# A change to a kernel

A Trainium2 kernel in raw Bass. Each change is traced through the code before it is run; then its result is given, and at the end why.

## The kernel

This version passes the check below. Parts that the changes do not touch are left out, as marked.

~~~python
from contextlib import ExitStack
import concourse.bass as bass
from concourse import mybir
F32 = mybir.dt.float32
BF16 = mybir.dt.bfloat16
I32 = mybir.dt.int32
ALU = mybir.AluOpType
ACT = mybir.ActivationFunctionType
AXX = mybir.AxisListType.X
P = 128
B, L, D = 4, 1024, 128
TPB = L // P
NT = B * TPB
NH, HD = 16, 8
GH = 4
NG = NH // GH
NSTEP = B * NG
NBUF = 4
TERMS = 6
SCALE = float(HD) ** -0.5
NEG = -1.0e30
def ds(start, size):
    return bass.ds(start, size)
def wait(e, sem, value):
    if not (isinstance(value, int) and value <= 0):
        e.wait_ge(sem, value)
def alone(e, core):
    e.sem_inc(core.s_alone, 1)
def batches(e):
    yield 0
    with e.Fori(1, B) as b:
        yield b
# ... lines 33 to 40 left out
class Chain:
    def __init__(self, e, sem):
        self.e, self.sem, self.base, self.n = e, sem, 0, 0
    def __call__(self, ins):
        ins.then_inc(self.sem, 1)
        self.n += 1
        return ins
    def sync(self):
        self.e.wait_ge(self.sem, self.base + self.n)
    def at(self, base):
        self.base, self.n = base, 0
class Core:
    def __init__(self, nc, ctx, ins):
        self.nc, self.ctx, self.ins = nc, ctx, ins
        self.layer_ctx = None
        self.s_w, self.n_w = {}, {}
        self.programs = {"tensor": [], "scalar": [], "vector": [], "gpsimd": [], "sync": []}
        self.x = self.sb("x", [P, NT, D], F32)
        self.ident = self.sb("ident", [P, P], F32)
        self.ident_bf = self.sb("ident_bf", [P, P], BF16)
        self.neghalf = self.sb("neghalf", [P, TPB], F32)
        self.ps = ctx.enter_context(nc.psum_tensor("ps", [P, 8, 512], F32))
        self.s_set = self.kept_sem("constants_set")
# ... lines 64 to 67 left out
        self.prev = None
    def sb(self, name, shape, dt, ctx=None):
        return (ctx or self.layer_ctx or self.ctx).enter_context(self.nc.sbuf_tensor(name, shape, dt))
    def kept_sem(self, name):
        return self.ctx.enter_context(self.nc.semaphore(name))
    def sem(self, name):
        s = self.layer_ctx.enter_context(self.nc.semaphore(name))
        self.used.append(s)
        return s
# ... lines 77 to 97 left out
        self.prev = (self.s_clear, k + 1)
    def begin_layer(self):
        self.layer_ctx = ExitStack()
    def load(self, name, tile, key):
        if name not in self.s_w:
            self.s_w[name], self.n_w[name] = self.kept_sem(name + "_w_loaded"), 0
        sem = self.s_w[name]
        self.n_w[name] += 16
        self.add("sync", lambda e: e.dma_start(tile[:], self.ins[key]).then_inc(sem, 16))
    def dram(self, name, shape, dt):
        return self.nc.dram_tensor(name, shape, dt).ap()
    def add(self, engine, fn):
        self.programs[engine].append(fn)
class Norm:
    def __init__(self, core, name, ctx, banks, eps=1e-5):
        self.c, self.banks, self.eps = core, banks, eps
        self.stats = core.sb(name + "_stats", [P, TPB, 6], F32, ctx)
        self.mv = core.sb(name + "_mv", [P, TPB, 2], F32, ctx)
        self.rstd = core.sb(name + "_rstd", [P, TPB], F32, ctx)
        self.xn = core.sb(name + "_xn", [P, TPB, D], F32, ctx)
        self.xT = core.sb(name + "_xT", [P, L], F32, ctx)
        self.s_stats = core.sem(name + "_stats_done")
        self.s_mv = core.sem(name + "_meanvar_ready")
        self.s_eps = core.sem(name + "_eps_added")
        self.s_rstd = core.sem(name + "_rstd_ready")
        self.s_xn = core.sem(name + "_normed")
        self.s_tp = core.sem(name + "_transposed")
# ... lines 125 to 141 left out
    def gpsimd(self, e, b):
        e.wait_ge(self.s_mv, (b + 1) * TPB)
        wait(e, self.s_xn, b * TPB)
        alone(e, self.c)
        e.tensor_scalar(self.rstd[:, :], self.mv[:, :, 1], self.eps, None, ALU.add).then_inc(self.s_eps, 1)
        e.wait_ge(self.s_eps, b + 1)
        e.tensor_tensor(self.rstd[:, :], self.rstd[:, :], self.c.neghalf[:, :], ALU.pow).then_inc(self.s_rstd, 1)
    def tensor(self, e, b):
        e.wait_ge(self.s_xn, (b + 1) * TPB)
        wait(e, self.s_xT, 2 * b)
        for t in range(TPB):
            m = e.transpose(self.c.ps[:, self.banks[t // 4], (t % 4) * P:(t % 4 + 1) * P], self.xn[:, t, :], self.c.ident[:, :])
        m.then_inc(self.s_tp, 1)
    def scalar(self, e, b):
        e.wait_ge(self.s_tp, b + 1)
        for h in range(2):
            e.activation(self.xT[:, h * 512:(h + 1) * 512], self.c.ps[:, self.banks[h], :], ACT.Copy).then_inc(self.s_xT, 1)
# ... lines 159 to 161 left out
        norm = Norm(core, name, ctx, (0, 1))
# ... lines 163 to 165 left out
    prev = core.prev
# ... lines 167 to 171 left out
    s_y = core.sem(name + "_down_ready")
# ... lines 173 to 196 left out
    def scalar(e):
        e.wait_ge(*prev)
        for b in batches(e):
            wait(e, s_up, HC * b)
            norm.scalar(e, b)
            for j in range(HC):
                e.wait_ge(s_gate, HC * b + j + 1)
                wait(e, s_h, HC * b + j)
                e.activation(sil[:, :], c.ps[:, GB[0]:GB[0] + 2, :].rearrange("p a n -> p (a n)"), ACT.Silu, scale=scale).then_inc(s_sil, 1)
                e.wait_ge(s_up, HC * b + j + 1)
                e.activation(up[:, :], c.ps[:, UB[0]:UB[0] + 2, :].rearrange("p a n -> p (a n)"), ACT.Copy, scale=scale).then_inc(s_upc, 1)
# ... lines 208 to 221 left out
    def gpsimd(e):
        e.wait_ge(*prev)
        for b in batches(e):
            norm.gpsimd(e, b)
# ... lines 226 to 229 left out
    core.prev = (s_x, B)
# ... lines 231 to 234 left out
QT = TPB
class Step:
    def __init__(self, u, k):
        self.u, self.k = u, k
        self.v = k if isinstance(u, int) else u * NBUF + k
        self.rounds = k // NBUF if isinstance(u, int) else u + k // NBUF
# ... lines 241 to 251 left out
def split(e, chain, src, parts, rest, core):
    chain(e.tensor_copy(parts[0], src))
    chain.sync()
    chain(e.tensor_tensor(rest, src, parts[0], ALU.subtract))
    chain.sync()
    alone(e, core)
    chain(e.tensor_copy(parts[1], rest))
    chain.sync()
    return chain(e.tensor_tensor(parts[2], rest, parts[1], ALU.subtract))
def attention(core, name, w, bias=None, rms=None, causal=False, v_bias=None):
# ... lines 262 to 266 left out
    prev = core.prev
    qd = c.dram(name + "_q_parts_dram", [3, NSTEP, GH, HD, L], BF16)
    kd = c.dram(name + "_k_parts_dram", [3, NSTEP, GH, HD, L], BF16)
    md = c.dram(name + "_max_parts_dram", [2, 4, GH * QT, 3, 32], BF16)
    ctx = ExitStack()
    o = c.sb(name + "_o", [P, NSTEP, QT, GH * HD], F32, ctx)
    v = c.sb(name + "_v", [P, NSTEP, QT, GH * HD], F32, ctx)
    actx = ExitStack()
    norm = Norm(core, name, actx, (0, 1))
    qf = [c.sb(f"{name}_{n}_full", [P, L], F32, actx) for n in "qk"]
    rest = [c.sb(f"{name}_{n}_rest", [P, L], F32, actx) for n in "qk"]
    parts = [c.sb(f"{name}_{n}_parts", [P, 3, L], BF16, actx) for n in "qk"]
    if rms:
        sq = [c.sb(f"{name}_{n}_squares", [P, L], F32, actx) for n in "qk"]
        mean = [c.sb(f"{name}_{n}_mean", [P, L], F32, actx) for n in "qk"]
        s_ln = [c.sem(f"{name}_{n}_logarithm_ready") for n in "qk"]
        s_sq = [c.sem(f"{name}_{n}_squared") for n in "qk"]
        s_ms = [c.sem(f"{name}_{n}_sums_ready") for n in "qk"]
        s_mean = [c.sem(f"{name}_{n}_mean_copied") for n in "qk"]
        s_rs = [c.sem(f"{name}_{n}_rsqrt_ready") for n in "qk"]
        s_qn = [c.sem(f"{name}_{n}_rmsnormed") for n in "qk"]
    actx.close()
    s_proj = [c.sem(f"{name}_{n}_projected") for n in "qkv"]
    s_qf = [c.sem(f"{name}_{n}_copied") for n in "qk"]
    s_v = c.sem(name + "_v_copied")
    s_split = [c.sem(f"{name}_{n}_split") for n in "qk"]
    s_pw = [c.sem(f"{name}_{n}_parts_written") for n in "qk"]
# ... lines 294 to 368 left out
        src = rest[n] if rms else qf[n]
# ... lines 370 to 382 left out
        ch = [Chain(e, s_split[0]), Chain(e, s_split[1])]
# ... lines 384 to 395 left out
        ch = Chain(e, s_split[1])
# ... lines 397 to 405 left out
    qs = c.sb(name + "_q_stack", [P, NBUF, GH, L], BF16, bctx)
    ks = c.sb(name + "_k_stack", [P, NBUF, GH, L], BF16, bctx)
    pr = c.sb(name + "_probs", [P, 2, GH, L], F32, bctx)
    vs = c.sb(name + "_v_stage", [P, 2, QT, GH, 32], F32, bctx)
    acc = c.sb(name + "_acc", [P, L], F32, bctx)
    mx = c.sb(name + "_max_pieces", [P, GH, QT, 2], F32, bctx)
    nm = c.sb(name + "_negmax", [P, GH * QT], F32, bctx)
    nmt = c.sb(name + "_negmax_t", [P, 32], F32, bctx)
    nmr = c.sb(name + "_negmax_rest", [P, 32], F32, bctx)
    nmp = c.sb(name + "_negmax_parts", [P, 3, 32], BF16, bctx)
    rec = c.sb(name + "_recip", [P, QT, GH], F32, bctx)
    bctx.close()
    s_ld = [c.sem(f"{name}_qk_loaded{i}") for i in range(NBUF)]
# ... lines 419 to 421 left out
    s_pv = c.sem(name + "_pv_done")
    s_acc = c.sem(name + "_acc_copied")
    s_ot = c.sem(name + "_outputs_transposed")
    s_on = c.sem(name + "_outputs_normed")
    s_s = c.sem(name + "_scores_ready")
    s_mx = c.sem(name + "_max_taken")
    s_mch = c.sem(name + "_max_steps")
    s_mw = c.sem(name + "_max_written")
    s_mr = c.sem(name + "_max_rows_ready")
    s_vs = c.sem(name + "_v_staged")
    s_rec = c.sem(name + "_recip_ready")
# ... lines 433 to 439 left out
    for qt in range(QT):
# ... lines 441 to 450 left out
        j, qt, half, k0, k1 = pieces[n]
# ... lines 452 to 465 left out
        kt, j = n // GH, n % GH
# ... lines 467 to 480 left out
    def pv_tensor(e, s, kt, par, halves=(0, 1)):
# ... lines 482 to 487 left out
        for half in halves:
# ... lines 489 to 504 left out
        done = 0
# ... lines 506 to 538 left out
        j, qt, half, k0, k1 = pieces[n]
# ... lines 540 to 556 left out
        src = c.ps[:, 6:8, :].rearrange("p a (t j d) -> p (a t) j d", t=4, j=GH)
# ... lines 558 to 576 left out
    def load(e, s):
        buf = s.k % NBUF
        for dst, src, order in ((qs, qd, Q_PARTS), (ks, kd, K_PARTS)):
            for i, p in enumerate(order):
                e.dma_start(dst[i * HD:(i + 1) * HD, buf, :, :], src[p, ds(s.v, 1)].rearrange("a j d t -> d (a j) t")).then_inc(s_ld[buf], 16)
        if alibi:
            e.dma_start(ks[ROWS:ROWS + BIAS_ROWS, buf, :, :], c.ins["bias_k"][ds(s.v, 1)].rearrange("a r j t -> (a r) j t")).then_inc(s_ld[buf], 16)
    def max_rows(e, s):
        half = s.k % 2
        e.wait_ge(s_mch, MCH * (s.v + 1))
        alone(e, c)
        wait(e, s_mr, 48 * (s.v - 1) if not isinstance(s.v, int) or s.v > 1 else 0)
        alone(e, c)
        e.dma_start(md[half].rearrange("i c r u -> (i c) r u"), nmp[:, :, :]).then_inc(s_mw, 16)
        e.wait_ge(s_mw, 16 * (s.v + 1))
        alone(e, c)
        for r in range(3):
            e.dma_start(qs[KMAX + r:KMAX + r + 1, s.k % NBUF, :, :].rearrange("r j (t i u) -> r (j t) i u", t=QT, i=4),
                        md[half, :, :, r:r + 1, :].rearrange("i c r u -> r c i u")).then_inc(s_mr, 16)
# ... lines 596 to 615 left out
    def attn_vector(e):
        chain = Chain(e, s_mch)
# ... lines 618 to 641 left out
    def attn_sync(e):
# ... lines 643 to 646 left out
        for buf in range(NBUF):
            e.dma_start(ks[KMAX:KEXP, buf, :, :], c.ins["ones3"]).then_inc(s_row, 16)
            if alibi:
                e.dma_start(qs[ROWS:KMAX, buf, :, :], c.ins["bias_q"]).then_inc(s_row, 16)
            else:
                e.dma_start(qs[ROWS:KMAX, buf, :, :], c.ins["zero_rows"]).then_inc(s_row, 16)
                e.dma_start(ks[ROWS:KMAX, buf, :, :], c.ins["zero_rows"]).then_inc(s_row, 16)
# ... lines 654 to 669 left out
    core.add("tensor", attn_tensor)
    core.add("scalar", attn_scalar)
    core.add("vector", attn_vector)
# ... lines 673 to 678 stand in the diff
        on = c.sb(name + "_o_batch", [P, QT, NG, GH * HD], F32, ctx)
        oT = c.sb(name + "_oT", [P, L], F32, ctx)
    octx.close()
    s_on = c.sem(name + "_o_staged")
    s_tp = c.sem(name + "_oT_transposed")
    s_oT = c.sem(name + "_oT_ready")
    s_y = c.sem(name + "_projected_out")
    s_x = c.sem(name + "_residual_ready")
    def gpsimd(e):
        e.wait_ge(*o_ready)
        for b in batches(e):
            wait(e, s_tp, b)
            alone(e, c)
            e.tensor_copy(on[:, :, :, :].rearrange("p t g d -> p g t d"), o[:, ds(b * NG, NG), :, :]).then_inc(s_on, 1)
    def tensor(e):
        e.wait_ge(*o_ready)
        for b in batches(e):
            e.wait_ge(s_on, b + 1)
            wait(e, s_oT, 2 * b)
            for t in range(QT):
                m = e.transpose(c.ps[:, t // 4, (t % 4) * P:(t % 4 + 1) * P], on[:, t, :, :].rearrange("p g d -> p (g d)"), c.ident[:, :])
            m.then_inc(s_tp, 1)
            e.wait_ge(s_oT, 2 * (b + 1))
            wait(e, s_x, b)
            for t in range(QT):
                m = e.matmul(c.ps[:, 2 + t // 4, (t % 4) * P:(t % 4 + 1) * P], oT[:, t * P:(t + 1) * P], wo, start=True, stop=True)
            m.then_inc(s_y, 1)
    def scalar(e):
        e.wait_ge(*o_ready)
        for b in batches(e):
            e.wait_ge(s_tp, b + 1)
            wait(e, s_y, b)
            alone(e, c)
            for k in range(2):
                e.activation(oT[:, k * 512:(k + 1) * 512], c.ps[:, k, :], ACT.Copy).then_inc(s_oT, 1)
    def vector(e):
        e.wait_ge(*o_ready)
        for b in batches(e):
            e.wait_ge(s_y, b + 1)
            xb = c.x[:, ds(b * TPB, TPB), :].rearrange("p t d -> p (t d)")
            e.scalar_tensor_tensor(out=xb, in0=c.ps[:, 2:4, :].rearrange("p a n -> p (a n)"), scalar=1.0,
                                   in1=xb, op0=ALU.mult, op1=ALU.add).then_inc(s_x, 1)
    for n, f in (("gpsimd", gpsimd), ("tensor", tensor), ("scalar", scalar), ("vector", vector)):
        core.add(n, f)
    core.prev = (s_x, B)
# ... lines 724 to 728 left out
def attn_alibi(core, name):
    w = load_weights(core, name, "w_alibi")
    core.mask_q = core.sb("mask_q", [P, P], BF16)
    core.mask_k = core.sb("mask_k", [P, P], BF16)
    core.load(name, core.mask_q, "mask_q")
    core.load(name, core.mask_k, "mask_k")
    ctx, o, ready, _ = attention(core, name, w, causal=True)
    out_proj(core, name, o, ready, ctx, w[:, 3 * P:4 * P])
# ... lines 737 to 744 stand in the diff
    w2 = core.sb(name + "_w2", [P, NE, NF, D], F32)
# ... lines 746 to 753 stand in the diff
        a = a.astype(np.float64)
        out = []
        for _ in range(3):
            p = a.astype(np.float32).astype(bf)
            out.append(p)
            a = a - p.astype(np.float64)
        return out
# ... lines 761 to 767 stand in the diff
    r["mask_q"] = np.where(q[None, :] > q[:, None], NEG, 0.0).astype(bf)
    r["mask_k"] = np.ascontiguousarray(r["mask_q"].T)
    ratio = 2.0 ** (-8.0 / NH)
    slope = np.array([np.float32(ratio ** (i + 1)) for i in range(NH)], np.float64) / SCALE
# ... lines 772 to 774 left out
    rows = np.zeros((NH, 9, L))
# ... lines 776 to 779 left out
DH, DK = 4, 32
CS = 32
# ... lines 782 to 796 left out
DW_ROWS = DW_HM + DH
DM_UP, DM_IN, DM_ID, DM_BD, DM_M = 0, P, 2 * P, 3 * P, 4 * P
DM_C = DM_M + (NLV + 1) * P
def delta(core, name):
# ... lines 801 to 806 left out
    s_w, n_w = core.s_w[name], core.n_w[name]
    prev = core.prev
    H4 = lambda ap, n=P: ap.unsqueeze(1).to_broadcast([P, DH, n])
    with ExitStack() as ctx:
        norm = Norm(core, name, ctx, (0, 1))
        sb = lambda n, shape, dt=F32: c.sb(f"{name}_{n}", shape, dt, ctx)
# ... lines 813 to 816 left out
        sq = sb("squares", [P, 2, L])
# ... lines 818 to 837 left out
        ks = sb("state_step", [P, P])
        ut = sb("u_of_tile", [P, 2, P])
        scr = fl
        mean = sb("branch_means", [P, 4 * 32])
# ... lines 842 to 844 left out
        rows = sb("gate_rows", [P, 64])
        half = sb("neghalf", [P, 32])
        h1 = km[:, 0:2, :]
    S = lambda n: c.sem(f"{name}_{n}")
    s_pj, s_pjc, s_bt = S("projected"), S("projection_copied"), S("beta_ready")
    s_v, s_cv, s_act, s_sq, s_ss, s_ri = S("vector_steps"), S("conv_ready"), S("conv_activated"), S("squares_ready"), S("sums_ready"), S("inverse_norms_ready")
# ... lines 851 to 853 left out
    s_y, s_ym, s_z, s_uw, s_uwc, s_wt, s_wtc = S("ax_ready"), S("ax_masked"), S("xax_ready"), S("uw_ready"), S("uw_copied"), S("w_transposed"), S("wT_copied")
# ... lines 855 to 863 left out
    R = lambda i, n: w[:, DW_ROWS + i:DW_ROWS + i + n]
# ... lines 865 to 1154 left out
        ch = Chain(e, s_v)
# ... lines 1156 to 1252 left out
            def slot(i, s):
                v = st[:, :, :, :].rearrange("p t h (k s) -> p t h k s", s=4)[:, :, :, 2 * i:2 * i + 2, s]
                return v.rearrange("p t h k -> p k (t h)")
# ... lines 1256 to 1320 left out
    def gpsimd(e):
        e.wait_ge(*prev)
        e.wait_ge(s_w, n_w)
        e.memset(half[:, :], -0.5).then_inc(s_hf, 1)
        e.wait_ge(s_hf, 1)
        def rest(b):
            start(e, b)
            e.wait_ge(s_vp, b + 1)
            alone(e, c)
            pool_taps(e, b)
            e.wait_ge(s_ms, b + 1)
            e.tensor_tensor(mean[:, 64:96], mean[:, 32:64], half[:, :], ALU.pow).then_inc(s_rr, 1)
        one_ahead(e, lambda b: norm.gpsimd(e, b), rest)
# ... lines 1334 to 1336 left out
    core.prev = (s_res, B)
# ... lines 1338 to 1342 left out
    w1 = m("W1")
# ... lines 1344 to 1346 left out
    rows = np.concatenate([m("b2"), m("base_bias").reshape(-1), m("log_temp"), m("conv_residual_logit"), np.tile(m("rms_w"), DH)])
# ... lines 1348 to 1356 left out
    full = [(chunk & (i[:, None] < i[None, :])).astype(one), (chunk & (i[:, None] <= i[None, :])).astype(one), np.eye(P, dtype=one), chunk.astype(one)]
# ... lines 1358 to 1362 left out
SI = SH * SP
TAPS = 7
NC_ = TPB
# ... lines 1366 to 1370 left out
MW_ROWS = MW_FD + 2 * SH
MW_N = MW_ROWS + 20 + SI
def mamba(core, name):
# ... lines 1374 to 1377 left out
    s_w, n_w = core.s_w[name], core.n_w[name]
    prev = core.prev
    with ExitStack() as ctx:
        norm = Norm(core, name, ctx, (0, 1))
        sb = lambda n, shape, dt=F32: c.sb(f"{name}_{n}", shape, dt, ctx)
# ... lines 1383 to 1567 left out
    def vector(e):
# ... lines 1569 to 1577 left out
        def rest(b):
# ... lines 1579 to 1615 left out
            for n, (i, d) in enumerate(order):
                ch = chunk(i, d)
# ... lines 1618 to 1646 left out
            xb = c.x[:, ds(b * TPB, TPB), :].rearrange("p t d -> p (t d)")
# ... lines 1648 to 1651 left out
    def gpsimd(e):
        e.wait_ge(*prev)
        e.wait_ge(s_w, n_w)
        def rest(b):
            start(e, b)
            e.wait_ge(s_a, b + 1)
            for n, (i, d) in enumerate(order):
                ch = chunk(i, d)
# ... lines 1660 to 1665 left out
            for n, (i, d) in enumerate(order):
                ch = chunk(i, d)
# ... lines 1668 to 1682 left out
            e.tensor_tensor(ri[:, :], ri[:, :], c.neghalf[:, :], ALU.pow).then_inc(s_ri, 1)
# ... lines 1684 to 1687 left out
def layout_mamba(f, r, np):
# ... lines 1689 to 1695 left out
    wo = m("W_out").T
# ... lines 1697 to 1700 left out
    rows = np.concatenate([m("dt_bias"), m("dt_bias"), m("A_log"), m("A_log"), m("Dp"), m("norm_w")])
    cols += [np.broadcast_to(rows, (P, rows.size))]
    r["w_mamba"] = np.ascontiguousarray(np.concatenate(cols, 1))
    i = np.arange(P)
# ... lines 1705 to 1718 stand in the diff
        hid = c.sb(name + "_hidden", [P, 2, NF, L], F32, ctx)
        ff = c.sb(name + "_ff", [P, TPB, D], F32, ctx)
        weighed = c.sb(name + "_router_products", [P, TPB, D], F32, ctx)
        st = c.sb(name + "_stats2", [P, TPB, 6], F32, ctx)
        mv = c.sb(name + "_mv2", [P, TPB, 2], F32, ctx)
        rs = c.sb(name + "_rstd2", [P, TPB], F32, ctx)
        key = c.sb(name + "_key", [P, TPB], F32, ctx)
        kr = c.sb(name + "_key_rounded", [P, TPB], F32, ctx)
        ki = c.sb(name + "_key_int", [P, TPB], I32, ctx)
# ... lines 1728 to 1747 stand in the diff
                e.tensor_scalar(rs[:, :], mv[:, :, 1], 1e-5, None, ALU.add).then_inc(s_epsd, 1)
                e.wait_ge(s_epsd, 2 * b + k + 1)
# ... lines 1750 to 1761 stand in the diff
            for t in range(QT):
                m = e.matmul(c.ps[:, 2 + t // 4, (t % 4) * P:(t % 4 + 1) * P], oT[:, t * P:(t + 1) * P], wo, start=True, stop=True)
            m.then_inc(s_y, 1)
            e.wait_ge(s_x1, b + 1)
            for t in range(TPB):
# ... lines 1767 to 1772 stand in the diff
                        u = NF * x + j
                        wait(e, s_hr, NE * NF * b + u - 1)
# ... lines 1775 to 1777 left out
                if x > 0:
# ... lines 1779 to 1781 left out
                    for t in range(TPB):
                        for j in range(NF):
                            m = e.matmul(c.ps[:, 2 * (y % 2) + t // 4, (t % 4) * P:(t % 4 + 1) * P], hid[:, y % 2, j, t * P:(t + 1) * P], w2[:, y, j, :],
                                         start=(j == 0), stop=(j == NF - 1))
# ... lines 1786 to 1792 stand in the diff
            for k in range(2):
                e.activation(oT[:, k * 512:(k + 1) * 512], c.ps[:, k, :], ACT.Copy).then_inc(s_oT, 1)
# ... lines 1795 to 1797 left out
            for k in range(2):
                e.activation(x1T[:, k * 512:(k + 1) * 512], c.ps[:, k, :], ACT.Copy).then_inc(s_x1T, 1)
            for x in range(NE):
                for j in range(NF):
# ... lines 1802 to 1807 left out
                    e.activation(hid[:, x % 2, j, :], c.ps[:, bank:bank + 2, :].rearrange("p a n -> p (a n)"), ACT.Relu, bias=b1[:, u:u + 1]).then_inc(s_hr, 1)
    def tiled(row):
        return rows[:, row:row + 1, :].to_broadcast([P, TPB, D])
# ... lines 1811 to 1817 stand in the diff
                chain.sync()
            def layer_norm(src, k):
                for t in range(TPB):
# ... lines 1821 to 1827 left out
                e.wait_ge(s_rs, 2 * b + k + 1)
# ... lines 1829 to 1832 left out
            e.wait_ge(s_y, b + 1)
            e.wait_ge(norm.s_xn, TPB * (b + 1))
# ... lines 1835 to 1872 left out
            xb = c.x[:, ds(b * TPB, TPB), :].rearrange("p t d -> p (t d)")
            e.tensor_tensor(xb, xb, ff[:, :, :].rearrange("p t d -> p (t d)"), ALU.add).then_inc(s_x, 1)
# ... lines 1875 to 1877 left out
        core.add(n, f)
    core.prev = (s_x, B)
def layout_moe(f, r, np):
# ... lines 1881 to 1887 stand in the diff
    r["moe_rows"] = np.ascontiguousarray(np.broadcast_to(np.stack(rows)[None], (P, len(rows), D)))
LAYER_BUILDERS = {'alibi': attn_alibi, 'rmsattn': attn_rms, 'moeattn': attn_moe, 'delta': delta, 'mamba': mamba, 'moe': moe}
LAYOUTS = (layout_attn, layout_delta, layout_mamba, layout_moe, )
LAYERS = ("alibi", "ffn0", "delta", "ffn1", "mamba", "moeattn0", "rmsattn", "moeattn1")
def program(nc, ins, out):
    import numpy as np
    with ExitStack() as ctx:
# ... lines 1895 to 1897 left out
        s_set = core.s_set
# ... lines 1899 to 1903 left out
        def sync_start(e):
            e.dma_start(core.x[:, :, :], ins["x"]).then_inc(s_x, 16)
            e.dma_start(core.ident[:, :], ins["ident"]).then_inc(s_const, 16)
            e.dma_start(wint[:, :], ins["w_int"]).then_inc(s_wi, 16)
        def vector_start(e):
            e.wait_ge(s_const, 16)
            e.tensor_copy(core.ident_bf[:, :], core.ident[:, :]).then_inc(s_set, 1)
# ... lines 1911 to 1930 left out
        prev = core.prev
# ... lines 1932 to 1939 left out
        def _(e):
# ... lines 1941 to 1943 left out
        def _(e):
# ... lines 1945 to 1947 left out
        def _(e):
# ... lines 1949 to 1951 left out
        def _(e):
# ... lines 1953 to 1955 left out
        def _(e):
# ... lines 1957 to 1969 left out
def kernel(**inputs):
# ... lines 1971 to 1975 left out
    feed, ins = {}, {}
    for name, a in arrays.items():
        feed["in_" + name] = a
        ins[name] = nc.dram_tensor("in_" + name, a.shape, mybir.dt.from_np(a.dtype), kind="ExternalInput").ap()
# ... lines 1980 to 1983 left out
~~~

## The check

Each version is built for the chip and then run in the instruction-level simulator with its race detector on. The run must end, and the outputs must be finite and agree with the reference within bounds. A version can fail by a data race, a semaphore race, a deadlock, NaN or inf, wrong values, a read of memory that it has not written, or a refusal by the build. The simulator fills memory that was never written with NaN and refuses most reads of bytes that still belong to an earlier tile.

## Change 1, to the kernel above

~~~diff
--- before.py
+++ after.py
@@ -673,6 +673,440 @@
     core.add("gpsimd", attn_gpsimd)
     core.add("sync", attn_sync)
     return ctx, o, (s_on, NSTEP), s_acc
+PAIR_Q = (0, 1, 2, 0, 1, 0)
+PAIR_K = (0, 0, 0, 1, 1, 2)
+PK, PE_K = 48, 51
+RQ, RK, RP = 3, 3, 6
+LEAD = 28
+UPS = 32
+UPB = UPS * NG
+HSTEP = 16
+NU = NSTEP * UPS
+NHALF = NU // HSTEP
+class Ring:
+    def __init__(self, slots):
+        self.slots, self.at, self.n = slots, {}, 0
+    def put(self, key):
+        self.at[key] = self.n
+        self.n += 1
+    def slot(self, key):
+        return self.at[key] % self.slots
+    def done(self, key):
+        return self.at[key] + 1
+    def free(self, key):
+        return self.at[key] + 1 - self.slots
+class Events:
+    def __init__(self, sides, tail):
+        self.rows = []
+        self.e, self.m = Ring(2), Ring(3)
+        for u in range(-LEAD, NU + tail):
+            for kind, b in sides(u):
+                self.add(kind, b)
+            self.add("unit", u)
+    def add(self, kind, n):
+        self.rows.append((kind, n))
+        if kind in ("xT", "q", "k", "v", "q_sums", "k_sums", "oT"):
+            self.e.put((kind, n))
+        elif kind == "y":
+            self.m.put((kind, n, 0))
+            self.m.put((kind, n, 1))
+        elif kind == "unit":
+            u = n
+            if 0 <= u < NU:
+                self.e.put(("unit", u))
+            if 0 <= u + LEAD < NU:
+                self.m.put(("unit", u + LEAD, 0))
+                self.m.put(("unit", u + LEAD, 1))
+            i = ended_half(u)
+            if i is not None:
+                self.m.put(("out", i))
+def ended_half(u):
+    i = (u - 19) // HSTEP
+    return i if (u - 19) % HSTEP == 0 and 0 <= i < NHALF else None
+def copied_half(u):
+    i = (u - 17) // HSTEP
+    return i if (u - 17) % HSTEP == 0 and 0 <= i < NHALF else None
+def pair_attention(core, name, w, o, bias=None, rms=None, wo=None):
+    c = core
+    prev = core.prev
+    qd = c.dram(name + "_q_terms_dram", [NSTEP, 2, TERMS, 16, L], BF16)
+    kd = c.dram(name + "_k_terms_dram", [NSTEP, 2, TERMS, 16, L], BF16)
+    md = c.dram(name + "_max_parts_dram", [2, 16, 3, 4, 32], BF16)
+    ctx = ExitStack()
+    sb = lambda n, shape, dt=F32: c.sb(f"{name}_{n}", shape, dt, ctx)
+    stats, mv = sb("stats", [P, TPB, 6]), sb("mv", [P, TPB, 2])
+    rstd = sb("rstd", [P, TPB])
+    xn, xT = sb("xn", [P, TPB, D]), sb("xT", [P, L])
+    full = [sb(n + "_full", [P, L]) for n in "qk"]
+    rest = sb("split_rest", [P, L])
+    parts = [sb(n + "_parts", [P, 3, L], BF16) for n in "qk"]
+    if rms:
+        sq = [sb(n + "_squares", [P, L]) for n in "qk"]
+        mean = [sb(n + "_mean", [P, L]) for n in "qk"]
+        eps = sb("eps", [P, 1])
+    v = sb("v", [P, 2, TPB, NH, 16])
+    qs = sb("q_stack", [P, RQ, 2, L], BF16)
+    ks = sb("k_stack", [P, RK, 2, L], BF16)
+    pr = sb("probs", [P, RP, 2, 512])
+    acc = sb("acc", [P, 2, 512])
+    mx = sb("max_pieces", [P, 2, 16, 2])
+    nm = sb("negmax", [P, 2, 32])
+    nmt = sb("negmax_t", [P, 2, 32])
+    nmr = sb("negmax_rest", [P, 32])
+    nmp = sb("negmax_parts", [P, 2, 3, 32], BF16)
+    rec = sb("recip", [P, 4, GH])
+    if wo is not None:
+        oT = sb("oT", [P, L])
+    ctx.close()
+    S = lambda n: c.sem(f"{name}_{n}")
+    s_set, s_zero, s_ones = S("buffers_set"), S("v_cleared"), S("ones_loaded")
+    s_stats, s_mv, s_eps, s_rstd, s_xn = S("stats_done"), S("meanvar_ready"), S("eps_added"), S("rstd_ready"), S("normed")
+    s_ef, s_ed = S("exp_banks_full"), S("exp_banks_done")
+    s_mf, s_md = S("max_banks_full"), S("max_banks_done")
+    s_pv, s_acc, s_rec = S("pv_done"), S("acc_copied"), S("recip_ready")
+    s_nm, s_nmt, s_mch, s_mw = S("negmax_ready"), S("negmax_transposed"), S("max_split_steps"), S("max_written")
+    s_mr = [S(f"max_rows_ready{i}") for i in range(2)]
+    s_ld = [S(f"stacks_loaded{i}") for i in range(RQ)]
+    s_ch, s_pw = [S(n + "_split_steps") for n in "qk"], [S(n + "_parts_written") for n in "qk"]
+    if rms:
+        s_sq, s_rs = [S(n + "_squared") for n in "qk"], S("rsqrt_ready")
+    loaded = (c.s_w[name], c.n_w[name])
+    NSPLIT = 5 if rms else 4
+    NSET = 3 + (rms is not None)
+    PROJ = [("norm", 2), ("xn", 4), ("xT", 14), ("q", 18), ("k", 21), ("v", 24)]
+    if rms:
+        PROJ += [("q_sums", 27), ("k_sums", 29), ("rsqrt", 30)]
+    PROJ += [(f"split{k}", 33 + k) for k in range(2 * NSPLIT)] + [("store", 46)]
+    OUT = [("oT", 6), ("y", 10)] if wo is not None else []
+    def sides(u):
+        for kind, at in PROJ:
+            if u == -LEAD:
+                yield kind, 0
+            elif u > 0 and u % UPB == at and u // UPB + 1 < B:
+                yield kind, u // UPB + 1
+        for kind, at in OUT:
+            if u >= UPB and u % UPB == at:
+                yield kind, u // UPB - 1
+    ev = Events(sides, 20 if wo is None else 24)
+    E, M = ev.e, ev.m
+    def ebank(key):
+        return 2 * E.slot(key)
+    def eflat(key):
+        return c.ps[:, ebank(key):ebank(key) + 2, :].rearrange("p a n -> p (a n)")
+    def mbank(key):
+        return 4 + M.slot(key)
+    def place(u):
+        s, i = u // UPS, u // HSTEP
+        return s, s % RQ, i % 2, u % HSTEP // 2, u % 2
+    def tensor(e):
+        e.wait_ge(*prev)
+        e.wait_ge(*loaded)
+        e.wait_ge(s_set, NSET)
+        def take_e(key):
+            wait(e, s_ed, E.free(key))
+        def take_m(key):
+            wait(e, s_md, M.free(key))
+        def unit(u):
+            m = u + LEAD
+            if 0 <= u < NU:
+                s, buf, half, kt, pair = place(u)
+                if u % HSTEP == 0:
+                    i = u // HSTEP
+                    e.wait_ge(s_mr[i % 2], 64 * (i // 2 + 1))
+                key = ("unit", u)
+                take_e(key)
+                for r in range(2):
+                    R = slice(64 * r, 64 * r + PE_K)
+                    ins = e.matmul(c.ps[:, ebank(key) + r, :], ks[R, buf, pair, kt * P:(kt + 1) * P], qs[R, buf, pair, half * 512:half * 512 + 512], start=True, stop=True)
+                ins.then_inc(s_ef, 1)
+            if 0 <= m < NU:
+                s, buf, half, n, pair = place(m)
+                qt, kh = half * 4 + n // 2, n % 2
+                if m % UPS == 0:
+                    e.wait_ge(s_ld[buf], 64 * (s // RQ + 1))
+                for r in range(2):
+                    R = slice(64 * r, 64 * r + PK)
+                    key = ("unit", m, r)
+                    take_m(key)
+                    e.matmul(c.ps[:, mbank(key), :], qs[R, buf, pair, qt * P:(qt + 1) * P], ks[R, buf, pair, kh * 512:kh * 512 + 512], start=True, stop=True).then_inc(s_mf, 1)
+            if u % 2 and 0 <= u - 3 < NU:
+                pv(u - 3)
+            i = ended_half(u)
+            if i is not None:
+                key = ("out", i)
+                e.wait_ge(s_acc, i + 1)
+                take_m(key)
+                for t in range(4):
+                    ins = e.transpose(c.ps[:, mbank(key), t * P:(t + 1) * P], acc[:, i % 2, t * P:(t + 1) * P], c.ident[:, :])
+                ins.then_inc(s_mf, 1)
+        def pv(u):
+            s, buf, half, kt, pair = place(u)
+            b, g = s // NG, s % NG
+            e.wait_ge(s_ed, E.done(("unit", u + 1)))
+            if kt == 0:
+                wait(e, s_acc, u // HSTEP)
+                e.wait_ge(s_ed, E.done(("v", b)))
+            for j in range(GH):
+                ins = e.matmul(c.ps[32 * j:32 * j + 16, 7, :], v[:, b % 2, kt, GH * g + j, :], pr[:, (u + j // 2) % RP, j % 2, :],
+                               start=(kt == 0), stop=(kt == TPB - 1), skip_group_check=True)
+            ins.then_inc(s_pv, 1)
+        def transposes(key, src):
+            take_e(key)
+            for t in range(TPB):
+                ins = e.transpose(c.ps[:, ebank(key) + t // 4, (t % 4) * P:(t % 4 + 1) * P], src(t), c.ident[:, :])
+            ins.then_inc(s_ef, 1)
+        def wide(key, weights, src):
+            take_e(key)
+            for k in range(2):
+                ins = e.matmul(c.ps[:, ebank(key) + k, :], weights, src[:, k * 512:(k + 1) * 512], start=True, stop=True)
+            ins.then_inc(s_ef, 1)
+        for kind, n in ev.rows:
+            if kind == "unit":
+                unit(n)
+            elif kind == "xT":
+                e.wait_ge(s_xn, TPB * (n + 1))
+                transposes((kind, n), lambda t: xn[:, t, :])
+            elif kind in ("q", "k"):
+                i = "qk".index(kind)
+                e.wait_ge(s_ed, E.done(("xT", n)))
+                wide((kind, n), w[:, i * P:(i + 1) * P], xT)
+            elif kind == "v":
+                take_e((kind, n))
+                for t in range(TPB):
+                    ins = e.matmul(c.ps[:, ebank((kind, n)) + t // 4, (t % 4) * P:(t % 4 + 1) * P], xT[:, t * P:(t + 1) * P], w[:, 2 * P:3 * P], start=True, stop=True)
+                ins.then_inc(s_ef, 1)
+            elif kind in ("q_sums", "k_sums"):
+                i = "qk".index(kind[0])
+                e.wait_ge(s_sq[i], n + 1)
+                wide((kind, n), c.head_ones, sq[i])
+            elif kind == "oT":
+                e.wait_ge(s_md, M.done(("out", 2 * NG * (n + 1) - 1)))
+                transposes((kind, n), lambda t: o[:, n, t, :])
+            elif kind == "y":
+                e.wait_ge(s_ed, E.done(("oT", n)))
+                for k in range(2):
+                    key = (kind, n, k)
+                    take_m(key)
+                    for t in range(4):
+                        T = slice((4 * k + t) * P, (4 * k + t + 1) * P)
+                        ins = e.matmul(c.ps[:, mbank(key), t * P:(t + 1) * P], oT[:, T], wo, start=True, stop=True)
+                    ins.then_inc(s_mf, 1)
+    def scalar(e):
+        e.wait_ge(*prev)
+        e.wait_ge(*loaded)
+        e.wait_ge(s_set, NSET)
+        def unit(u):
+            if 0 <= u < NU:
+                e.wait_ge(s_ef, E.done(("unit", u)))
+                wait(e, s_pv, (u - RP) // 2 + 1)
+                e.activation(pr[:, u % RP, :, :].rearrange("p a n -> p (a n)"), eflat(("unit", u)), ACT.Exp, scale=SCALE).then_inc(s_ed, 1)
+            i = copied_half(u)
+            if i is not None:
+                e.wait_ge(s_pv, 8 * (i + 1))
+                if i >= 2:
+                    e.wait_ge(s_mf, M.done(("out", i - 2)))
+                e.activation(acc[:, i % 2, :], c.ps[:, 7, :], ACT.Copy).then_inc(s_acc, 1)
+        for kind, n in ev.rows:
+            if kind == "unit":
+                unit(n)
+            elif kind == "xT":
+                e.wait_ge(s_ef, E.done((kind, n)))
+                e.activation(xT[:, :], eflat((kind, n)), ACT.Copy).then_inc(s_ed, 1)
+            elif kind in ("q", "k"):
+                i = "qk".index(kind)
+                e.wait_ge(s_ef, E.done((kind, n)))
+                wait(e, s_ch[i], NSPLIT * n)
+                if rms:
+                    e.activation(sq[i][:, :], eflat((kind, n)), ACT.Square).then_inc(s_sq[i], 1)
+                    e.activation(full[i][:, :], eflat((kind, n)), ACT.Copy, scale=rms[0][:, i:i + 1]).then_inc(s_ed, 1)
+                else:
+                    e.activation(full[i][:, :], eflat((kind, n)), ACT.Identity, bias=bias[:, i:i + 1]).then_inc(s_ed, 1)
+            elif kind == "v":
+                e.wait_ge(s_ef, E.done((kind, n)))
+                if n >= 2:
+                    e.wait_ge(s_pv, 64 * (n - 1))
+                e.activation(v[:, n % 2, :, :, 0:HD], eflat((kind, n)).rearrange("p (t h d) -> p t h d", t=TPB, d=HD), ACT.Copy).then_inc(s_ed, 1)
+            elif kind in ("q_sums", "k_sums"):
+                i = "qk".index(kind[0])
+                e.wait_ge(s_ef, E.done((kind, n)))
+                wait(e, s_ch[i], NSPLIT * (n - 1) + 1)
+                e.activation(mean[i][:, :], eflat((kind, n)), ACT.Ln, scale=1.0 / HD, bias=eps[:, 0:1]).then_inc(s_ed, 1)
+            elif kind == "rsqrt":
+                for i in range(2):
+                    e.wait_ge(s_ed, E.done(("qk"[i] + "_sums", n)))
+                    e.activation(mean[i][:, :], mean[i][:, :], ACT.Exp, scale=-0.5).then_inc(s_rs, 1)
+            elif kind == "oT":
+                e.wait_ge(s_ef, E.done((kind, n)))
+                if n:
+                    e.wait_ge(s_mf, M.done(("y", n - 1, 1)))
+                e.activation(oT[:, :], eflat((kind, n)), ACT.Copy).then_inc(s_ed, 1)
+    def vector(e):
+        e.wait_ge(*prev)
+        e.wait_ge(*loaded)
+        e.memset(c.ps[:, 7, :], 0.0).then_inc(s_set, 1)
+        e.memset(nm[:, :, :], 0.0).then_inc(s_set, 1)
+        e.wait_ge(s_set, NSET)
+        def negate(j):
+            e.wait_ge(s_md, M.done(("unit", HSTEP * j + HSTEP - 1, 1)))
+            wait(e, s_nmt, j - 1)
+            e.tensor_reduce(nm[:, j % 2, 0:16], mx[:, j % 2, :, :], AXX, ALU.max, negate=True).then_inc(s_nm, 1)
+        def turn(j):
+            e.wait_ge(s_nm, j + 1)
+            wait(e, s_mch, NSPLIT * (j - 1))
+            e.transpose(nmt[:, j % 2, :], nm[:, j % 2, :]).then_inc(s_nmt, 1)
+        def unit(u):
+            m = u + LEAD
+            j = m // HSTEP - 1
+            if 0 <= m < NU:
+                s, buf, half, n, pair = place(m)
+                for r in range(2):
+                    key = ("unit", m, r)
+                    e.wait_ge(s_mf, M.done(key))
+                    if n == 0 and pair == 0 and r == 0:
+                        wait(e, s_nm, m // HSTEP - 1)
+                    e.tensor_reduce(mx[:, m // HSTEP % 2, 8 * r + 4 * pair + n // 2, n % 2:n % 2 + 1], c.ps[:, mbank(key), :], AXX, ALU.max).then_inc(s_md, 1)
+            if 0 <= j < NHALF and m % HSTEP == 0:
+                negate(j)
+            if 0 <= j < NHALF and m % HSTEP == 1:
+                turn(j)
+            i = ended_half(u)
+            if i is not None:
+                key = ("out", i)
+                e.wait_ge(s_mf, M.done(key))
+                if i:
+                    e.wait_ge(s_md, M.done(("out", i - 1)))
+                src = c.ps[:, mbank(key), :].rearrange("p (t j d) -> p t j d", t=4, j=GH)
+                e.reciprocal(rec[:, :, :], src[:, :, :, HD]).then_inc(s_rec, 1)
+                e.wait_ge(s_rec, i + 1)
+                b, g, half = i // 8, i % 8 // 2, i % 2
+                dst = o[:, b, 4 * half:4 * half + 4, 32 * g:32 * g + 32].rearrange("p t (j d) -> p t j d", j=GH)
+                e.tensor_tensor(dst, src[:, :, :, 0:HD], rec[:, :, :].unsqueeze(3).to_broadcast([P, 4, GH, HD]), ALU.mult).then_inc(s_md, 1)
+        for kind, n in ev.rows:
+            if kind == "unit":
+                unit(n)
+            elif kind == "norm":
+                for t in range(TPB):
+                    e.bn_stats(stats[:, t, :], c.x[:, n * TPB + t, :]).then_inc(s_stats, 1)
+                e.wait_ge(s_stats, (n + 1) * TPB)
+                wait(e, s_xn, TPB * n)
+                for t in range(TPB):
+                    e.bn_aggr(mv[:, t, :], stats[:, t, :]).then_inc(s_mv, 1)
+            elif kind == "y":
+                for k in range(2):
+                    key = (kind, n, k)
+                    e.wait_ge(s_mf, M.done(key))
+                    xb = c.x[:, n * TPB + 4 * k:n * TPB + 4 * k + 4, :].rearrange("p t d -> p (t d)")
+                    e.scalar_tensor_tensor(out=xb, in0=c.ps[:, mbank(key), :], scalar=1.0, in1=xb, op0=ALU.mult, op1=ALU.add).then_inc(s_md, 1)
+    def gpsimd(e):
+        e.wait_ge(*prev)
+        e.memset(v[:, :, :, :, :], 0.0).then_inc(s_zero, 1)
+        e.wait_ge(s_zero, 1)
+        ch = [Chain(e, s_ch[0]), Chain(e, s_ch[1])]
+        cm = Chain(e, s_mch)
+        def max_split(j):
+            e.wait_ge(s_nmt, j + 1)
+            if j >= 2:
+                e.wait_ge(s_mw, 64 * (j - 1))
+            cm.at(NSPLIT * j)
+            split(e, cm, nmt[:, j % 2, :], [nmp[:, j % 2, i, :] for i in range(3)], nmr[:, :], c)
+        def split_step(n, i, k):
+            src, chain = full[i][:, :], ch[i]
+            part = [parts[i][:, r, :] for r in range(3)]
+            if k == 0:
+                chain.at(NSPLIT * n)
+                e.wait_ge(s_ed, E.done(("qk"[i], n)))
+                if rms:
+                    e.wait_ge(s_rs, 2 * n + i + 1)
+                    chain(e.tensor_tensor(src, src, mean[i][:, :], ALU.mult))
+                    return
+            k -= NSPLIT - 4
+            chain.sync()
+            if k == 0:
+                wait(e, s_pw[i], 96 * n)
+                chain(e.tensor_copy(part[0], src))
+            elif k == 1:
+                if i:
+                    e.wait_ge(s_ch[0], NSPLIT * (n + 1))
+                elif n:
+                    e.wait_ge(s_ch[1], NSPLIT * n)
+                chain(e.tensor_tensor(rest[:, :], src, part[0], ALU.subtract))
+            elif k == 2:
+                chain(e.tensor_copy(part[1], rest[:, :]))
+            else:
+                chain(e.tensor_tensor(part[2], rest[:, :], part[1], ALU.subtract))
+        e.memset(v[:, :, :, :, HD:HD + 1], 1.0).then_inc(s_set, 1)
+        if rms:
+            e.memset(eps[:, :], rms[1]).then_inc(s_set, 1)
+        e.wait_ge(s_set, NSET)
+        for kind, n in ev.rows:
+            if kind == "unit":
+                m = n + LEAD
+                if m % HSTEP == 1 and 0 <= m // HSTEP - 1 < NHALF:
+                    max_split(m // HSTEP - 1)
+            elif kind == "norm":
+                e.wait_ge(s_mv, (n + 1) * TPB)
+                e.tensor_scalar(rstd[:, :], mv[:, :, 1], 1e-5, None, ALU.add).then_inc(s_eps, 1)
+                e.wait_ge(s_eps, n + 1)
+                e.tensor_tensor(rstd[:, :], rstd[:, :], c.neghalf[:, :], ALU.pow).then_inc(s_rstd, 1)
+            elif kind == "xn":
+                e.wait_ge(s_rstd, n + 1)
+                if n:
+                    e.wait_ge(s_ef, E.done(("xT", n - 1)))
+                for t in range(TPB):
+                    e.tensor_scalar(xn[:, t, :], c.x[:, n * TPB + t, :], mv[:, t, 0:1], rstd[:, t:t + 1], ALU.subtract, ALU.mult).then_inc(s_xn, 1)
+            elif kind.startswith("split"):
+                split_step(n, int(kind[5:]) // NSPLIT, int(kind[5:]) % NSPLIT)
+    def sync(e):
+        e.wait_ge(*prev)
+        for buf in range(RK):
+            for r in range(2):
+                e.dma_start(ks[64 * r + PK:64 * r + PE_K, buf, :, :], c.ins["ones3"][:, 0:2, :]).then_inc(s_ones, 16)
+        e.wait_ge(s_ones, 96)
+        def load(s):
+            buf, b = s % RQ, s // NG
+            if s >= RQ:
+                e.wait_ge(s_ef, E.done(("unit", UPS * (s - RQ) + UPS - 1)))
+            for i in range(2):
+                e.wait_ge(s_pw[i], 96 * (b + 1))
+            for r in range(2):
+                for dst, src in ((qs, qd), (ks, kd)):
+                    e.dma_start(dst[64 * r:64 * r + PK, buf, :, :], src[s, r].rearrange("i (d a) t -> (i d) a t", a=2)).then_inc(s_ld[buf], 16)
+        def max_rows(j):
+            buf, half, par = j // 2 % RQ, j % 2, j % 2
+            e.wait_ge(s_mch, NSPLIT * (j + 1))
+            if j >= 2:
+                e.wait_ge(s_mr[par], 64 * (j // 2))
+            for i in range(4):
+                e.dma_start(md[par, :, :, i], nmp[32 * i:32 * i + 16, par, :, :]).then_inc(s_mw, 16)
+            e.wait_ge(s_mw, 64 * (j + 1))
+            for r in range(2):
+                for pair in range(2):
+                    k = 8 * r + 4 * pair
+                    e.dma_start(qs[64 * r + PK:64 * r + PE_K, buf, pair, half * 512:half * 512 + 512].rearrange("r (t q) -> r t q", t=4),
+                                md[par, k:k + 4].rearrange("t r i u -> r t (i u)")).then_inc(s_mr[par], 16)
+        for kind, n in ev.rows:
+            if kind == "unit":
+                m = n + LEAD
+                if m % HSTEP == 1 and 0 <= m // HSTEP - 1 < NHALF:
+                    max_rows(m // HSTEP - 1)
+                if n == -LEAD:
+                    for s in range(RQ):
+                        load(s)
+                if n > 0 and n % UPS == 1 and n // UPS + RQ - 1 < NSTEP:
+                    load(n // UPS + RQ - 1)
+            elif kind == "store":
+                for i, (dst, order) in enumerate(((qd, PAIR_Q), (kd, PAIR_K))):
+                    e.wait_ge(s_ch[i], NSPLIT * (n + 1))
+                    for k, p in enumerate(order):
+                        e.dma_start(dst[n * NG:(n + 1) * NG, :, k].rearrange("g r m t -> (g r) m t"), parts[i][:, p, :]).then_inc(s_pw[i], 16)
+    core.add("tensor", tensor)
+    core.add("scalar", scalar)
+    core.add("vector", vector)
+    core.add("gpsimd", gpsimd)
+    core.add("sync", sync)
+    if wo is not None:
+        core.prev = (s_md, M.done(("y", B - 1, 1)))
+    return s_md, M.done(("out", NHALF - 1))
 def out_proj(core, name, o, o_ready, octx, wo):
     c = core
     with ExitStack() as ctx:
@@ -737,8 +1171,8 @@
 def attn_rms(core, name):
     w = load_weights(core, name, "w_rms")
     core.head_ones = w[:, 4 * P:5 * P]
-    ctx, o, ready, _ = attention(core, name, w, rms=(w[:, 5 * P:5 * P + 2], 1.1920929e-07))
-    out_proj(core, name, o, ready, ctx, w[:, 3 * P:4 * P])
+    o = core.sb(name + "_o", [P, B, TPB, D], F32)
+    pair_attention(core, name, w, o, rms=(w[:, 5 * P:5 * P + 2], 1.1920929e-07), wo=w[:, 3 * P:4 * P])
 def attn_moe(core, name):
     w = load_weights(core, name, "w_moe")
     w1 = core.sb(name + "_w1", [P, NE, NF * P], F32)
@@ -746,8 +1180,11 @@
     rows = core.sb(name + "_rows", [P, 7 + NE, D], F32)
     for tile, key in ((w1, "moe_w1"), (w2, "moe_w2"), (rows, "moe_rows")):
         core.load(name, tile, key)
-    ctx, o, ready, _ = attention(core, name, w, bias=w[:, 4 * P:4 * P + 2], v_bias=rows[:, VB, :])
-    moe(core, name, o, ready, ctx, w, w1, w2, rows)
+    o = core.sb(name + "_o", [P, B, TPB, D], F32)
+    ready = pair_attention(core, name, w, o, bias=w[:, 4 * P:4 * P + 2])
+    moe(core, name, o, ready, w, w1, w2, rows)
+def pair_order(np):
+    return np.arange(D).reshape(NG, 2, 2, HD).transpose(0, 2, 3, 1).reshape(D)
 def layout_attn(f, r, np):
     bf = mybir.dt.np(BF16)
     def parts(a):
@@ -761,7 +1198,9 @@
     r["w_alibi"] = np.concatenate([f("L0_attn_a_" + n + "_w") for n in "qkvo"], 1)
     ones = np.kron(np.eye(NH), np.ones((HD, HD))).astype(np.float32)
     col = lambda n: np.tile(f(n), NH)[:, None]
-    r["w_rms"] = np.concatenate([f("L1_attn_b_W" + n).T for n in "qkvo"] + [ones, col("L1_attn_b_qn_w"), col("L1_attn_b_kn_w")], 1)
+    turn = pair_order(np)
+    wq, wk, wv, wo = [f("L1_attn_b_W" + n).T for n in "qkvo"]
+    r["w_rms"] = np.concatenate([wq[:, turn], wk[:, turn], wv, wo, ones[turn][:, turn], col("L1_attn_b_qn_w")[turn], col("L1_attn_b_kn_w")[turn]], 1)
     r["zero_rows"] = np.zeros((17, GH, L), bf)
     r["ones3"] = np.ones((3, GH, L), bf)
     q = np.arange(P)
@@ -1705,14 +2144,13 @@
     r["triangles"] = np.ascontiguousarray(np.stack([i[:, None] < i[None, :], i[:, None] > i[None, :], np.ones((P, P), bool)], 1).astype(np.float32))
 NE, NF = 4, 4
 VB, OB, G1, B1, G2, B2, RW = range(7)
-def moe(core, name, o, o_ready, octx, w, w1, w2, rows):
+def moe(core, name, o, o_ready, w, w1, w2, rows):
     c = core
     wo = w[:, 3 * P:4 * P]
     b1 = w[:, 4 * P + 2:4 * P + 2 + NE * NF]
     rb = w[:, 4 * P + 18:4 * P + 19]
     with ExitStack() as ctx:
         norm = Norm(core, name + "_post", ctx, (0, 1))
-        on = c.sb(name + "_o_batch", [P, QT, NG, GH * HD], F32, ctx)
         oT = c.sb(name + "_oT", [P, L], F32, ctx)
         x1 = c.sb(name + "_x1", [P, TPB, D], F32, ctx)
         x1T = c.sb(name + "_x1T", [P, L], F32, ctx)
@@ -1728,20 +2166,16 @@
         kg = c.sb(name + "_key_above", [P, TPB], F32, ctx)
         kq = c.sb(name + "_key_quarter", [P, TPB], F32, ctx)
         mask = c.sb(name + "_mask", [P, NE, TPB], F32, ctx)
-    octx.close()
     S = lambda n: c.sem(f"{name}_{n}")
-    s_on, s_tp, s_oT, s_y = S("o_staged"), S("oT_transposed"), S("oT_ready"), S("projected_out")
+    s_ob, s_tp, s_oT, s_y = S("out_bias_ready"), S("oT_transposed"), S("oT_ready"), S("projected_out")
     s_dv, s_var, s_rs, s_epsd = S("vector_steps"), S("variances_ready"), S("rstd2_ready"), S("eps2_added")
     s_x1, s_x1t, s_x1T = S("x1_ready"), S("x1_transposed"), S("x1T_ready")
     s_h, s_hr, s_e, s_ea, s_x = S("hidden_ready"), S("hidden_activated"), S("expert_out_ready"), S("expert_out_added"), S("residual_ready")
     DV = 118
     def gpsimd(e):
         e.wait_ge(*o_ready)
-        for b in batches(e):
+        for b in range(B):
             norm.gpsimd(e, b)
-            wait(e, s_tp, b)
-            alone(e, c)
-            e.tensor_copy(on[:, :, :, :].rearrange("p t g d -> p g t d"), o[:, ds(b * NG, NG), :, :]).then_inc(s_on, 1)
             for k in range(2):
                 e.wait_ge(s_var, 2 * b + k + 1)
                 alone(e, c)
@@ -1750,12 +2184,12 @@
                 e.tensor_tensor(rs[:, :], rs[:, :], c.neghalf[:, :], ALU.pow).then_inc(s_rs, 1)
     def tensor(e):
         e.wait_ge(*o_ready)
-        for b in batches(e):
-            e.wait_ge(s_on, b + 1)
+        e.matmul(c.ps[:, 4, 0:P], w[:, 4 * P + 19:5 * P + 19], wo, start=True, stop=True).then_inc(s_ob, 1)
+        for b in range(B):
             wait(e, s_oT, 2 * b)
             wait(e, s_x1T, 2 * b)
             for t in range(QT):
-                m = e.transpose(c.ps[:, t // 4, (t % 4) * P:(t % 4 + 1) * P], on[:, t, :, :].rearrange("p g d -> p (g d)"), c.ident[:, :])
+                m = e.transpose(c.ps[:, t // 4, (t % 4) * P:(t % 4 + 1) * P], o[:, b, t, :], c.ident[:, :])
             m.then_inc(s_tp, 1)
             e.wait_ge(s_oT, 2 * (b + 1))
             wait(e, s_ea, NE * b)
@@ -1767,6 +2201,7 @@
                 m = e.transpose(c.ps[:, t // 4, (t % 4) * P:(t % 4 + 1) * P], x1[:, t, :], c.ident[:, :])
             m.then_inc(s_x1t, 1)
             e.wait_ge(s_x1T, 2 * (b + 1))
+            e.wait_ge(s_ob, 2)
             for x in range(NE + 1):
                 if x < NE:
                     for j in range(NF):
@@ -1786,7 +2221,7 @@
                     m.then_inc(s_e, 1)
     def scalar(e):
         e.wait_ge(*o_ready)
-        for b in batches(e):
+        for b in range(B):
             e.wait_ge(s_tp, b + 1)
             wait(e, s_y, b)
             alone(e, c)
@@ -1811,7 +2246,10 @@
     def vector(e):
         e.wait_ge(*o_ready)
         chain = Chain(e, s_dv)
-        for b in batches(e):
+        e.wait_ge(s_ob, 1)
+        e.tensor_tensor(rows[:, OB, :], rows[:, OB, :], c.ps[:, 4, 0:P], ALU.add).then_inc(s_ob, 1)
+        e.wait_ge(s_ob, 2)
+        for b in range(B):
             chain.at(DV * b)
             def step(ins):
                 chain(ins)
@@ -1881,7 +2319,9 @@
     m = lambda n: f("L1_ffn_" + n)
     col = lambda a: a.reshape(-1, 1)
     b1 = m("b1").reshape(NE * NF, P).T
-    r["w_moe"] = np.concatenate([m("Wq"), m("Wk"), m("Wv"), m("Wo"), col(m("bq")), col(m("bk")), b1, np.broadcast_to(m("router_b"), (P, 1))], 1)
+    turn = pair_order(np)
+    r["w_moe"] = np.concatenate([m("Wq")[:, turn], m("Wk")[:, turn], m("Wv"), m("Wo"), col(m("bq")[turn]), col(m("bk")[turn]), b1,
+                                 np.broadcast_to(m("router_b"), (P, 1)), np.broadcast_to(col(m("bv")), (P, P))], 1)
     r["moe_w1"] = np.ascontiguousarray(m("W1").transpose(1, 0, 2))
     r["moe_w2"] = np.ascontiguousarray(m("W2").reshape(NE, NF, P, D).transpose(2, 0, 1, 3))
     rows = [m("bv"), m("bo"), m("ln1_g"), m("ln1_b"), m("ln2_g"), m("ln2_b"), m("router_w")[:, 0]] + list(m("b2"))
~~~

### Trace

1. Hunks in order.
- Hunk 1 adds `pair_attention`: rings `E` (PSUM banks 0-3), `M` (banks 4-6), PV in bank 7, DRAM `qd`, `kd`, `md`, stacks `qs`/`ks` of 3 slots, and semaphores `s_ef/s_ed`, `s_mf/s_md`, `s_mch`, `s_mw`, `s_mr`, `s_ld`, `s_pw`, `s_ch`.
- Hunks 2-3: `attn_rms` and `attn_moe` call it; `o` becomes `[P, B, TPB, D]`; `pair_order` is added.
- Hunk 4: `w_rms` columns are permuted by `turn`.
- Hunks 5-9: `moe` drops `on`, `s_on` and `octx`; loops are unrolled with `range(B)`; an out-bias matmul goes into bank 4 with `s_ob`.
- Hunk 10: `w_moe` gains 128 columns of broadcast `bv` and permuted q/k.

2. Constants. NSTEP = 16, UPS = 32, NU = 512, HSTEP = 16, NHALF = 32, LEAD = 28. `NSPLIT = 5 if rms else 4`. The layers in order are alibi, ffn0, delta, ffn1, mamba, moeattn0 (no rms), rmsattn (rms), moeattn1.

3. Do the ring counts match the increments? For a unit row, `Events.add` puts the E key, then two M keys for u+28, then "out". The tensor engine issues `s_ef` once per exp unit, `s_mf` twice per max unit, then once for "out". Vector gives `s_md` in the same order: two reductions, then the `tensor_tensor` for "out". Scalar gives `s_ed` for xT, q, k, v, sums, units and oT in row order. `Ring.free` is at+1-slots, so with E of 2 slots the third key waits for the first. The counts agree.

4. PV and probs. `pv(u-3)` runs at odd u, so u=3 gives pv(0), which waits for `E.done(("unit", 1))`. Exp of unit 6 writes slot 0 and waits `s_pv >= (6-6)//2+1 = 1`, the pv that read units 0 and 1. `copied_half` gives i=0 at u=17, needing `s_pv >= 8`; pv(14) at u=17 is the eighth. pv(16) at u=19 then waits `s_acc >= 1`. Bank 7 is therefore read before it is restarted. The last half, i=31, is copied at u=513 and ended at u=515, within NU plus the tail of 20 or 24.

5. Stack loading. `load` issues 2 x 2 DMAs per step, 64 per slot, and the tensor wait is `64 * (s // RQ + 1)`. A slot is refilled after `E.done(("unit", UPS*(s-RQ)+UPS-1))`, the last reader. Load of step 4 (n=65) needs batch 1 parts, stored at u=46, ahead of it in the sync rows. `s_pw` rises by 6 x 16 = 96 per store, as the wait says.

6. Max rows without rms (moeattn0). `max_split(j)` does `cm.at(NSPLIT * j)` and calls `split`. The body of `split` has four chain calls: `tensor_copy(parts[0])`, a subtract, `tensor_copy(parts[1])`, a subtract. With NSPLIT = 4, after j=0 `s_mch` is 4, and `max_rows(0)` waits `NSPLIT * 1 = 4`. For j=1 the base is 4, the first sync waits 5, and the count is 5 after the copy. At j=31 the end value is 128. These are consistent.

7. The same with rms (rmsattn). Is `NSPLIT` = 5 right for `s_mch`? The fifth step belongs to `split_step`, where `k == 0` under `if rms:` adds the multiplication by `mean`; that chain is on `s_ch[i]` and counts five per batch: multiply, copy, subtract, copy, subtract. `max_split` has no such extra step: it calls the same `split` with its four increments. No other line in the function increments `s_mch`.

8. Run by hand in rmsattn. At unit row n=-11, m=17 and `max_split(0)` runs: base 0, syncs at 1, 2, 3, final value 4. On the sync queue the same row runs `max_rows(0)`: `e.wait_ge(s_mch, NSPLIT * (j + 1))` waits for 5. The semaphore holds 4.

9. Could the first increment of `max_split(1)` supply the fifth? It needs `s_nmt >= 2`, which needs `turn(1)`, then `negate(1)`, which waits `s_md >= M.done(("unit", 31, 1))`, so the max matmuls of m=28 to 31 must run. On the tensor queue m=28 belongs to row u=0, and inside `unit(0)` the exp part comes first: `e.wait_ge(s_mr[0], 64)`. `s_mr[0]` rises to 64 only in `max_rows(0)` on sync, after the wait for 5. The circle is closed: sync waits for gpsimd's fifth step, gpsimd waits for vector's `turn(1)`, vector waits at `s_mf` for m=28, and tensor waits for sync. Nothing else can break it.

10. Even with the fifth increment granted, `max_split(1)` would have base 5 and wait for 6 after its first copy, with the count at 5. So the numbering fails independently of LEAD.

11. Remaining places: operands. Score matmuls take partitions 64r to 64r+51, starting at 0 and 64; PV outputs start at 0, 32, 64, 96. Both meet the start-partition rule the Trainium skill gives in its tensor engine page. GpSimd's operands in `split_step` and `max_split` are all SBUF, and every PSUM access is on TensorE, ScalarE or VectorE. `src` and `rec` in the "out" multiply have only one PSUM tensor input.

12. Unwritten bytes. Bank 7 is zeroed before PV, so rows 16-31 of each quadrant hold zeros when `acc` is copied whole. `nm` columns 16-31 are zeroed before the 32x32 transpose. `v` is cleared and its column HD set to 1. `eps` is set before `s_set` reaches NSET = 4: two by vector, two by gpsimd. Stack rows 48-50 of `ks` come from `ones3`, waited for by `s_ones >= 96` ahead of the loads.

13. Space. Per partition `pr` is 24 KiB, `qs` and `ks` 12 KiB each, `v` 16 KiB, `parts` 12 KiB, `sq` and `mean` 16 KiB, `o` 16 KiB, `x` 16 KiB, and the other tiles about 30 KiB: roughly 155 KiB plus weights, well under 208 KiB. Whether the store's `"g r m t -> (g r) m t"` merges is answered by strides: g steps 2x6x16xL and r steps 6x16xL, so they merge.

14. `moe`. `s_ob` goes 1 from the matmul into bank 4 and 2 from vector's addition into `rows[:, OB, :]`; vector waits 1 then 2, and tensor waits 2 before the experts' banks are used. The columns 4P+19 to 5P+19 of `w_moe` hold `bv` as lhsT, giving bv times `wo` in every row. The reads of `o` are after `o_ready`. Parts of the loop bodies are left out and are not judged.

15. Weighing. moeattn0, with NSPLIT 4, shows no fault in the printed lines. rmsattn comes next and stops on every schedule: `s_mch` can reach only 4 while `max_rows(0)` needs 5. A race or build refusal in an unseen part would be only a possibility. The forecast is a deadlock in the rmsattn layer, at the first half.

Verdict before the run: it deadlocks (chance of passing: 3 in 100).

### Result

The version deadlocked.

~~~text
DeadlockException: Deadlock detected!
simulate(): machine quiescent with 25 timeline(s) still parked — deadlock:
  core 0 I-1019: parked on SemWait { wait: SyncWait { sync_type: semaphore, id: 176, ant_name: Some("rmsattn_max_split_steps"), wait_mode: sem_ge_imm, wait_value: Some(5), wait_reg: None }, receive_overhead_ns: 0 }
  core 0 I-23567: parked on SemWait { wait: SyncWait { sync_type: semaphore, id: 183, ant_name: Some("rmsattn_max_banks_full"), wait_mode: sem_ge_imm, wait_value: Some(57), wait_reg: None }, receive_overhead_ns: 7 }
  core 0 I-42324: parked on SemWait { wait: SyncWait { sync_type: semaphore, id: 174, ant_name: Some("rmsattn_max_rows_ready0"), wait_mode: sem_ge_imm, wait_value: Some(64), wait_reg: None }, receive_overhead_ns: 12 }
  core 0 I-4586: parked on SemWait { wait: SyncWait { sync_type: semaphore, id: 189, ant_name: Some("rmsattn_meanvar_ready"), wait_mode: sem_ge_imm, wait_value: Some(16), wait_reg: None }, receive_overhead_ns: 35 }
[cut]
~~~

## Trying a fix

Steps 7 to 9 found this: I-1019 parks on `rmsattn_max_split_steps` at 5; I-23567 at 57 (2*28+1, m=28) and I-42324 at 64 close the circle. I-4586, at 16, awaits batch 1's norm behind it. All three `s_mch` counts, `turn` included, need four steps; `s_ch` keeps five.

~~~diff
--- before.py
+++ after.py
@@ -773,4 +773,5 @@
     loaded = (c.s_w[name], c.n_w[name])
     NSPLIT = 5 if rms else 4
+    MSPLIT = 4
     NSET = 3 + (rms is not None)
     PROJ = [("norm", 2), ("xn", 4), ("xT", 14), ("q", 18), ("k", 21), ("v", 24)]
@@ -953,5 +954,5 @@
         def turn(j):
             e.wait_ge(s_nm, j + 1)
-            wait(e, s_mch, NSPLIT * (j - 1))
+            wait(e, s_mch, MSPLIT * (j - 1))
             e.transpose(nmt[:, j % 2, :], nm[:, j % 2, :]).then_inc(s_nmt, 1)
         def unit(u):
@@ -1008,5 +1009,5 @@
             if j >= 2:
                 e.wait_ge(s_mw, 64 * (j - 1))
-            cm.at(NSPLIT * j)
+            cm.at(MSPLIT * j)
             split(e, cm, nmt[:, j % 2, :], [nmp[:, j % 2, i, :] for i in range(3)], nmr[:, :], c)
         def split_step(n, i, k):
@@ -1074,5 +1075,5 @@
         def max_rows(j):
             buf, half, par = j // 2 % RQ, j % 2, j % 2
-            e.wait_ge(s_mch, NSPLIT * (j + 1))
+            e.wait_ge(s_mch, MSPLIT * (j + 1))
             if j >= 2:
                 e.wait_ge(s_mr[par], 64 * (j // 2))
~~~

Each `split` call gives four increments, so `max_rows(0)` passes at 4, `max_split(1)` starts from base 4, and `turn(2)` waits for the first split alone. In moeattn0 the values stay as they were. No tile or semaphore is added. The risk is a second fault in the parts only rmsattn runs: the sums, the `rsqrt` rows, the permuted weights and the `oT` and `y` rows. Their printed counts agree, so a pass is likely. Chance of passing: 85 in 100.

The patched version passed the check.

The pass confirms the three counts of four together; no run tested one alone, and the patched version was not run on a chip. The patch cures the fault and gives up no overlap or part of the change. The forecast's "permuted weights" are not among "parts only rmsattn runs": `layout_moe` permutes q and k too. The repeated `load(2)` in row u=1 remains to be mended; the pass does not prove it safe.

## Why change 1 failed

The rule comes from the code: a semaphore holds no more than the increments that have been able to run, so each chain's waits must count its own steps. Before the change `attn_rms` called `attention`, whose `max_rows` counts `s_mch` by `MCH`, not by `NSPLIT`.

By the code a chip would hang too, since the fifth increment could come only from the first copy of `max_split(1)`, which stands behind the same circle of waits.

The trace in hindsight. The forecast was right, and by the real cause. Steps 7 and 8 decided it.

Step 9 is partly false: "gpsimd waits for vector's `turn(1)`". `max_split(1)` belongs to m=33, row u=5. The batch 1 `norm` stands at u=2, so gpsimd parks first on `s_mv`. That wait also hangs on vector, so the circle holds.

Step 1 is false in "Hunk 10: `w_moe`" and "Hunks 5-9: `moe`": the diff has eleven hunks, `moe` takes 5 to 10, and `w_moe` is hunk 11.

The second numbering fault in step 10 is real by the code; the patched version removes it with `cm.at(MSPLIT * j)`. Step 14 set aside left-out loop bodies.

Step 5 is false in "64 per slot" and in the guard it gives every refill. At u=1 the sync rows call `load(n // UPS + RQ - 1)` = `load(2)` a second time, with no wait on `s_ef` since 2 is below `RQ`. So `s_ld[2]` can reach 128 before step 5 is loaded, and the wait of 128 for step 5 does not cover that load. This has no part in the deadlock, and the patched version keeps the line. Step 11 is false in "64r to 64r+51": the exp units' score matmuls end at partition 64r+50, as `PE_K` = 51 is the end of the slice, and the max units' at 64r+47, by `PK` = 48.

To carry over. When one constant counts the steps of two semaphore chains and a variant adds a step to only one, recount the increments of each chain in that variant against every wait and chain base that uses the constant.
